# A change to a kernel

A Trainium2 kernel in raw Bass. Each change is traced through the code before it is run; then its result is given, and at the end why.

## The inputs

From the reference program:

~~~python
kernel_name = 'mk_adj_preln_d4_adj_256_5be0ea'
~~~

The reference program's inputs, by name, type and shape:

~~~text
x: float32 [4096, 256]
adj: int32 [4096, 4096]
L0_gnn_W: float32 [256, 256]
L0_gnn_a: float32 [4, 128]
L1_gnn_W: float32 [256, 256]
L1_gnn_a: float32 [512, 1]
L2_gnn_weights: float32 [4, 256, 64]
L2_gnn_biases: float32 [4, 64]
L2_gnn_phis: float32 [4, 128, 1]
L3_gnn_Wq: float32 [256, 256]
L3_gnn_bq: float32 [256]
L3_gnn_Wk: float32 [256, 256]
L3_gnn_bk: float32 [256]
L3_gnn_Wv: float32 [256, 256]
L3_gnn_bv: float32 [256]
~~~

## The kernel

This version passes the check below. Parts that the changes do not touch are left out, as marked.

~~~python
import concourse.bass as bass
from concourse import mybir
from contextlib import ExitStack
F32 = mybir.dt.float32
BF16 = mybir.dt.bfloat16
FP8 = mybir.dt.float8e4
I32 = mybir.dt.int32
I16 = mybir.dt.int16
ALU = mybir.AluOpType
ACT = mybir.ActivationFunctionType
AX = mybir.AxisListType.X
P = 128
N = 4096
D = 256
T = N // P
SLOTS = 24
KT = 10
EC = KT * P
FW = 1296
EPS = 1e-5
SEG = -1e38
HC = 6
HE = HC * P
HW = HE + 8
AHEAD = 4
GW = D + 8
REACH = 4900.0
DEEP = 5
RING = 8
LOW = 2 * (3 * D + 8) + (3 * D + 8) + 4 * 264 + 2 * D + 4 * P
class Layer:
    def __init__(self, n, heads, slope, big):
        self.n, self.heads, self.slope, self.big = n, heads, slope, big
        self.hd = D // heads
        self.ring = 5 if n == 3 else RING
        self.cols = 2 * D if n == 3 else D + heads
        self.row = D + heads + SLOTS // 2 if n == 0 else self.cols
LAYERS = [Layer(0, 4, 0.2, 1e30), Layer(1, 1, 0.01, 9e15), Layer(2, 4, 0.2, 1e9), Layer(3, 4, None, None)]
def wide(ap, axis, n):
    a = ap.unsqueeze(axis)
    shape = list(a.shape)
    shape[axis] = n
    return a.to_broadcast(shape)
class Steps:
    def __init__(self, sem):
        self.sem, self.n = sem, 0
    def up(self):
        self.n += 1
        return self.n
# ... lines 50 to 72 left out
LOADS = (3, 3, 5, 6)
class Dense:
    def __init__(self, nc, ctx, own, io):
        self.io = io
        sem = lambda n: ctx.enter_context(nc.semaphore("g_" + n))
# ... lines 78 to 80 left out
        sb = lambda n, s, d=F32: own.enter_context(nc.sbuf_tensor("d_" + n, s, d))
        dr = lambda n, s: nc.dram_tensor("d_" + n, s, F32).ap()
# ... lines 83 to 104 left out
        self.s = sb("s", [P, 4])
        self.xd = [io["x"]] + [dr(f"x{n}", [N, D]) for n in range(1, 4)] + [io["out"]]
        self.vd, self.hd = dr("vd", [N, D]), dr("hd", [N, D])
        self.sid, self.sjd = dr("sid", [N, 4]), dr("sjd", [4, N])
        self.qd, self.kd = dr("qd", [P, 2, N]), dr("kd", [P, 2, N])
        self.rd = dr("rd", [P, T])
    def parts(self, L):
        cols = 3 * D if L.n == 3 else D + 2 * L.heads
        return [(0, min(cols, 512), 1)] + ([(512, cols, 2)] if cols > 512 else [])
    def weight_steps(self, L):
        return 0 if L.n == 3 else (8 if L.n == 2 else 4)
    def project_steps(self, L):
        v = 6 + 1 + len(self.parts(L)) + (2 if L.n == 3 else 0)
        p = 1 + len(self.parts(L)) + (2 if L.n == 3 else 0)
        return v, p, {0: 3, 1: 4, 2: 3, 3: 3}[L.n]
    def mask_steps(self, L):
        return 9 if L.n == 3 else (3 if L.n == 2 else 2)
    def head_steps(self, L):
        return (8 if L.n == 3 else 3) + 2 + 8 + 2, (8 if L.n == 3 else 0) + 8 + 1
    def head_loads(self, L):
        return 0 if L.n == 3 else 1
    def attend_steps(self, L):
        v, p = self.head_steps(L)
        return (self.mask_steps(L) + 4 * v * (L.heads // 4) + (v if L.heads == 1 else 0) + self.end_steps(L),
                (8 if L.n == 3 else 0) + L.heads * p, L.heads + (1 if L.n == 0 else 0),
                1 + (1 if L.n in (2, 3) else 0) + (1 if L.n < 3 else 0) + L.heads * self.head_loads(L) + 1
                + (1 if L.n == 1 else 0))
    def end_steps(self, L):
        return {0: 3, 1: 2, 2: 1, 3: 1}[L.n]
    def gpsimd(self, e):
        e.memset(self.ident[:], 0.0).then_inc(self.made)
        e.wait_ge(self.made, 1)
        e.affine_select(out=self.ident[:], in_=self.ident[:], compare_op=ALU.not_equal, fill=1.0, base=0,
                        pattern=[[-1, P]], channel_multiplier=1).then_inc(self.made)
        e.memset(self.one[:], 1.0).then_inc(self.made)
        e.iota(self.rows_[:], [[P, T]], base=0, channel_multiplier=1,
               allow_small_or_imprecise_dtypes=True).then_inc(self.made)
        e.iota(self.cols[:], [[1, N]], base=0, channel_multiplier=0,
               allow_small_or_imprecise_dtypes=True).then_inc(self.made)
    def scalar(self, e):
# ... lines 145 to 150 left out
        for L in LAYERS:
# ... lines 152 to 155 left out
            with e.Fori(0, T) as i:
# ... lines 157 to 165 left out
                else:
                    H = L.heads
# ... lines 168 to 209 left out
    def vector(self, e):
# ... lines 211 to 214 left out
        for L in LAYERS:
            H, hd = L.heads, L.hd
            if L.n < 3:
                e.wait_ge(self.w_load, 16 * sum(LOADS[0:L.n + 1]))
                e.wait_ge(self.made, 5)
                for s in (1, 0):
                    dst = D + (H if s == 0 else 0)
                    e.wait_ge(self.vec, v0)
                    e.tensor_tensor(c16[:, 0:2 * D].rearrange("p (k n) -> p k n", k=2), wx[:, :, 0:D],
                                    wide(ab[:, s, :], 1, 2), ALU.mult).then_inc(self.vec)
                    e.wait_ge(self.vec, v0 + 1)
                    e.tensor_reduce(wx[:, :, dst:dst + H],
# ... lines 227 to 345 left out
                    m = e.transpose(ps[0][:, P * k:P * k + P], self.h[:, P * k:P * k + P], self.ident[:])
                m.then_inc(self.mat)
                e.wait_ge(self.vec, i * nv + (v0 + 7))
                for a, b, k in self.parts(L):
                    for c in range(2):
                        m = e.matmul(ps[k][:, 0:b - a], self.hT[:, c, :], self.wx[:, c, a:b], start=(c == 0),
                                     stop=(c == 1 and L.n < 2))
                    if L.n >= 2:
                        m = e.matmul(ps[k][:, 0:b - a], self.one[0:1, :], self.bx[0:1, a:b], start=False, stop=True)
                    m.then_inc(self.mat)
                if L.n == 3:
                    e.wait_ge(self.vec, i * nv + (v0 + 9))
                    for j in range(2):
                        for k in range(2):
                            at = D * j + P * k
                            m = e.transpose(ps[j % 2 + 3][:, P * k:P * k + P], self.pr[:, at:at + P], self.ident[:])
                        m.then_inc(self.mat)
            ld, v0, a0, p0 = ld + T, v0 + nv * T, a0 + T, p0 + np * T
            e.wait_ge(self.v_load, 16 * (5 if L.n == 3 else L.n + 1))
            av, ap, aa, al = self.attend_steps(L)
            with e.Fori(0, T) as i:
                if L.n == 3:
                    for g in range(8):
                        e.wait_ge(self.vec, i * av + (v0 + (1 if g < 2 else g)))
                        for k in range(4):
                            at = 512 * g + P * k
                            m = e.transpose(ps[3 + g % 2][:, P * k:P * k + P], c16[:, at:at + P], self.ident[:])
                        m.then_inc(self.mat)
                    e.wait_ge(self.load, i * (16 * al) + 16 * (ld + 3))
                v = v0 + self.mask_steps(L)
                for h in range(H):
                    if L.n == 3:
                        r = 64 * (h % 2)
                        for g in range(8):
                            e.wait_ge(self.vec, i * av + (v + max(0, g - 1)))
                            e.matmul(ps[5 + g % 2][:], self.qT[r:r + 64, h // 2, :],
                                     self.kt[r:r + 64, h // 2, 512 * g:512 * g + 512], start=True,
                                     stop=True).then_inc(self.mat)
                        v += 8
                    else:
                        v += 3
                    e.wait_ge(self.act, i * aa + (a0 + h + 1))
                    for g in range(8):
                        e.wait_ge(self.vec, i * av + (v + 2 + max(0, g - 1)))
                        for k in range(4):
                            at = 512 * g + P * k
                            m = e.transpose(ps[g % 2][:, P * k:P * k + P], c16[:, at:at + P], self.ident[:])
                        m.then_inc(self.mat)
                    v += 10
                    e.wait_ge(self.vec, i * av + v)
                    for k in range(T):
                        m = e.matmul(ps[2][:, 0:hd], a16[:, P * k:P * k + P], self.v[:, k, hd * h:hd * h + hd],
                                     start=(k == 0), stop=(k == T - 1))
                    m.then_inc(self.mat)
                    v += 2
            ld, v0, a0, p0 = ld + al * T, v0 + av * T, a0 + aa * T, p0 + ap * T
class Sparse:
    def __init__(self, nc, ctx, io, ps):
        self.io, self.ps = io, ps
        sem = lambda n: ctx.enter_context(nc.semaphore("s_" + n))
        two = lambda n: [sem(n + "0"), sem(n + "1")]
        self.v = sem("v")
        self.vs = Steps(self.v)
        self.made, self.copied = sem("made"), sem("copied")
        self.adj_in, self.x_in = [sem(f"adj{n}") for n in range(4)], [sem(f"x{n}") for n in range(8)]
        self.w_in, self.w_ok, self.bs_in, self.bs_ok = sem("w_in"), sem("w_ok"), sem("bs_in"), sem("bs_ok")
        self.gw_in, self.squared, self.normsq, self.rooted_w = sem("gw_in"), sem("sq"), sem("nsq"), sem("rw")
        self.shifted_w, self.conv, self.keyed = sem("sw"), sem("conv"), sem("keyed")
        self.piled, self.worded, self.found = sem("piled"), sem("worded"), sem("found")
        self.lists, self.lists_out, self.ruled, self.offset = sem("lists"), sem("lists_out"), sem("ruled"), sem("off")
        self.voted, self.votes, self.flagged, self.flag = sem("voted"), sem("votes"), sem("flagged"), sem("flag")
        self.iotas, self.begun, self.signed, self.spanned = sem("iotas"), sem("begun"), sem("signed"), sem("spanned")
        self.split, self.rowed, self.taken, self.listed = sem("split"), sem("rowed"), sem("taken"), sem("listed")
        self.rel_t, self.irt_ok, self.seg_ok, self.seg_in = sem("rel_t"), sem("irt"), sem("seg_ok"), sem("seg_in")
        self.var_ok, self.rooted, self.normed = sem("var"), sem("rooted"), sem("normed")
        self.hidden, self.turned, self.hT_ok = sem("hidden"), sem("turned"), sem("hT")
        self.projected, self.tabbed, self.tab_out, self.si_ok = sem("proj"), sem("tabbed"), two("tab"), sem("si")
        self.q_proj, self.q0_ok, self.r_ok, self.q1_ok = sem("q_proj"), sem("q0"), sem("r"), sem("q1")
        self.q2_ok, self.q_st, self.q_in, self.q_exp, self.q_mul = sem("q2"), sem("q_st"), two("q_in"), sem("qe"), sem("qm")
        self.gat, self.d0_in = [sem(f"gat{n}") for n in range(8)], two("d0")
        self.expanded, self.raw_ok, self.dotted = sem("expanded"), sem("raw"), sem("dotted")
        self.turned_raw, self.shifted, self.back, self.p_ok = sem("traw"), sem("shifted"), sem("back"), sem("p")
        self.ones_ok, self.weighed, self.staged, self.S_ok, self.agg = (sem(n) for n in ("one", "wei", "sta", "S", "agg"))
        self.evac, self.x_new, self.ex_in, self.ex_out = sem("evac"), sem("x_new"), sem("ex_in"), sem("ex_out")
        self.missed_ok, self.met_sum, self.sym_ok, self.sym = sem("missed"), sem("met"), sem("sym_ok"), sem("sym")
        self.ruler = sem("ruler")
        self.out = sem("out")
        dr = lambda n, s, d=F32: nc.dram_tensor("s_" + n, s, d).ap()
        self.flag_d, self.sym_d = dr("flag", [1, 1], I32), dr("sym", [1, 1], I32)
        self.seg_d = dr("segments", [T, FW], BF16)
        self.tab_d = [dr(f"tab{L.n}", [N, L.row]) for L in LAYERS]
        self.q_d = dr("q", [N, 3 * D], BF16)
        def sb(n, s, d=F32, c=ctx):
            return c.enter_context(nc.sbuf_tensor("s_" + n, s, d))
        self.ident, self.ones, self.identb = sb("ident", [P, P]), sb("ones", [P, P]), sb("identb", [P, P], BF16)
        self.xs = sb("xs", [P, T, D])
        self.ST = sb("ST", [P, T, EC], FP8)
        ji = sb("ji", [P, T * SLOTS])
        self.lst = ji[:].rearrange("p (t s) -> p t s", t=T)
        self.irel, self.idx = (ji[:, T * KT * n:T * KT * (n + 1)].rearrange("p (t k) -> p t k", t=T) for n in range(2))
        self.idx = self.idx.bitcast(I32)
        self.bs, self.onesb = sb("bs", [3, 3 * D], BF16), sb("onesb", [3, P], BF16)
        self.stat = sb("stat", [P, 64])
        self.deg = sb("deg", [P, T])
        self.si3 = sb("si", [P, T, 3, 4], BF16)
        self.sr = sb("sr", [P, 8])
        self.tmp = sb("tmp", [P, 3, 512])
        self.qs = sb("qs", [P, 2, 3 * D], BF16)
        self.qr = self.tmp[:, 0, :].rearrange("p (j d) -> p j d", j=2)
        self.em = self.tmp[:, 0, 0:D]
        early = self.qs[:].rearrange("p b n -> p (b n)").bitcast(F32)
        self.lst16 = early[:, 0:T * SLOTS // 2]
        self.met = self.qs[:].rearrange("p b n -> p (b n)")[:, 0:20 * SLOTS]
        self.small = early[:, 480:736].rearrange("p (s t) -> p s t", s=8)
        with ExitStack() as tables:
            s2 = lambda n, s, d=F32: sb(n, s, d, tables)
            self.wx, self.bx = s2("wx", [P, 2, 3 * D + 8]), s2("bx", [1, 3 * D + 8])
            self.tb = s2("tb", [P, 4 * 264])
            self.tbt = self.tb[:].rearrange("p (j n) -> p j n", j=4)
            self.hb = s2("hb", [P, 2, D])
            self.hT = s2("hT", [P, 2, 2, P])
            with ExitStack() as own:
                s2 = lambda n, s, d=F32: sb(n, s, d, own)
                self.adj = s2("adj", [P, 4, 8, 512], I32)
                self.a8 = s2("a8", [P, 2, 8, 512], FP8)
                self.bits_f, self.bits_i = s2("bits_f", [P, 8]), s2("bits_i", [P, 8], I32)
                self.bits = s2("bits", [P, 9], BF16)
                self.wrow_f, self.wrow = s2("wrow_f", [1, T, 9]), s2("wrow", [1, 9 * T], BF16)
                self.keys, self.piles = s2("keys", [P, 2, 4, 256]), s2("piles", [P, 2, 4, T])
                self.w24 = s2("w24", [P, 4, SLOTS])
                self.wi, self.wf, self.base = s2("wi", [P, 96], I32), s2("wf", [P, 96]), s2("base", [P, 96])
                self.rest = s2("rest", [P, 96])
                self.top, self.exp = s2("top", [P, 4, DEEP, SLOTS]), s2("exp", [P, 4, DEEP, SLOTS], I32)
                self.cand = s2("cand", [P, 4, DEEP * SLOTS])
                self.st4 = s2("st4", [P, 48])
                self.flat, self.flag_t = s2("flat", [P, T, SLOTS]), s2("flag_t", [P, 1], I32)
            with ExitStack() as own:
                s2 = lambda n, s, d=F32: sb(n, s, d, own)
                s2("under", [P, 6 * KT * LAYERS[0].row])
                self.rh = [s2("rh0", [P, T, 26], BF16), s2("rh1", [P, T, 26], BF16)]
                self.kk, self.jv = s2("kk", [P, 40]), s2("jv", [P, 40])
                self.eix, self.i24 = s2("eix", [P, KT]), s2("i24", [P, SLOTS])
                u = s2("u", [P, 2 * EC + T * 26 + 40 * 24 + 16])
                self.iotaE = u[:, 0:EC]
                self.sgn = u[:, EC:2 * EC].bitcast(BF16).rearrange("p (b n) -> p b n", b=2)
                self.rl = u[:, 2 * EC:2 * EC + T * 26].rearrange("p (t s) -> p t s", t=T)
                self.eq = u[:, 2 * EC + T * 26:2 * EC + T * 26 + 960].rearrange("p (c s) -> p c s", c=40)
                self.segb, self.seg = u[0:T, 0:FW // 2].bitcast(BF16), u[0:T, EC:EC + FW]
                self.irt = u[0:T, 2 * EC + T * 26 + 40 * 24 + 16 - EC:]
        with ExitStack() as own:
            s2 = lambda n, s, d=F32: sb(n, s, d, own)
            self.gb = s2("gb", [P, LOW + RING * KT * LAYERS[0].row])
            self.S = s2("S", [P, 4, 4, P])
            self.F = s2("F", [16, HE])
            self.d0 = s2("d0", [16, 2, HW], BF16)
            self.pw = s2("pw", [P, 2, 20])
            self.sc, self.sc2 = s2("sc", [P, 80]), s2("sc2", [P, 96])
            self.y = s2("y", [P, D])
            self.rc = s2("rc", [P, 2, 4])
            self.own, self.hit, self.missed = s2("own", [P, 2, 20]), s2("hit", [P, 20]), s2("missed", [P, 18])
    def bank(self, b, a=0, n=512):
        return self.ps[:, 512 * b + a:512 * b + a + n]
    def rows(self, L, t, n=1):
        size = KT * L.row
        at = (0 if L.n == 3 else LOW) + t % L.ring * size
        return self.gb[:, at:at + n * size].rearrange("p (t k w) -> p t k w", t=n, k=KT)
    def landed(self, L, t):
        return 16 * KT * ((12 + t // L.ring if L.n == 3 else 4 * L.n + t // 8) + 1)
    def stored(self, l, m):
        return 16 * (8 * l + m // 2 + 1)
    def pcols(self, L):
        return slice(D - 4, D) if L.n == 3 else slice(D, D + L.heads)
    def pair_p(self, L, n):
        return self.rows(L, 2 * n, 2)[:, :, :, self.pcols(L)].rearrange("p t k h -> p k t h")
    def tile_p(self, L, t):
        return self.rows(L, t)[:, 0, :, self.pcols(L)]
    def out_bank(self, L, t):
        w = 260 if L.n == 3 else D + L.heads
        o = self.bank(4 + t % 2, 0, w)
        return (o, o[:, 4:260], o[:, 0:4]) if L.n == 3 else (o, o[:, 0:D], o[:, D:w])
    def p_bank(self, L):
        return self.bank({0: 0, 2: 1, 3: 1}[L.n], 0, KT * 2 * L.heads).rearrange("p (k t h) -> p k t h", k=KT, t=2)
    def ramp(self):
        return self.bank(1, 128, P)
    def many(self, U):
        u = U % 3
        return min(4, KT - 4 * u), 4 * u
    def sp_dma(self, e, out, src, sem):
        e.dma_start(out, src, allow_slow_non_contiguous=True).then_inc(sem, 16)
    def sp_weights(self, e, L):
        ab = self.tmp[:, 0, :].rearrange("p (s n) -> p s n", s=2)
        for out, src in weight_loads(L, self.io, self.wx, self.bx, ab):
            self.sp_dma(e, out, src, self.w_in)
    def sp_look(self, e):
        io = self.io
        x = io["x"].rearrange("(t p) d -> p t d", p=P)
        self.sp_dma(e, self.xs[:, 0:4, :], x[:, 0:4, :], self.x_in[0])
        self.sp_weights(e, LAYERS[0])
        for q in range(32):
            if q % 4 == 2 and q < 30:
                g = q // 4 + 1
                self.sp_dma(e, self.xs[:, 4 * g:4 * g + 4, :], x[:, 4 * g:4 * g + 4, :], self.x_in[g])
            if q >= 4:
                e.wait_ge(self.conv, q - 3)
            s, r = q // 4, q % 4
            self.sp_dma(e, self.adj[:, r], io["adj"].rearrange("(b p) n -> p b n", p=P)[
                :, 8 * r:8 * r + 8, 512 * s:512 * s + 512], self.adj_in[r])
            if q == 4:
                for j, n in enumerate("qk"):
                    a = GW + D * j
                    self.sp_dma(e, self.wx[:, :, a:a + D], io["W" + n].rearrange("(k p) n -> p k n", p=P), self.gw_in)
                    self.sp_dma(e, self.bx[0:1, a:a + D], io["b" + n].unsqueeze(0), self.gw_in)
        e.wait_ge(self.lists, 1)
        self.sp_dma(e, self.tab_d[0].rearrange("(t p) d -> p t d", p=P)[:, :, D + 4:D + 4 + SLOTS // 2],
                    self.lst16.rearrange("p (t s) -> p t s", t=T), self.lists_out)
        e.wait_ge(self.flagged, 1)
        self.sp_dma(e, self.flag_d, self.flag_i(), self.flag)
    def flag_i(self):
        return self.flag_t[0:1, :]
    def sp_edges(self, e):
        e.wait_ge(self.seg_ok, 1)
        self.sp_dma(e, self.seg_d, self.segb, self.seg_in)
        e.wait_ge(self.seg_in, 16)
    def sp_d0(self, e, L, n):
        b, H, G = n % 2, L.heads, 16 * L.n + n
        if G >= 2:
            e.wait_ge(self.shifted, G - 1)
        for half in range(2):
            self.sp_dma(e, self.d0[half * 2 * H:(half + 1) * 2 * H, b, :],
                        wide(self.seg_d[2 * n:2 * n + 2, 512 * half:512 * half + HW], 1, H), self.d0_in[b])
    def sp_q_load(self, e, t):
        e.wait_ge(self.q_st, 16 * 16 if t < 2 else 16 * (t // 2 + 1))
        if t >= 2:
            e.wait_ge(self.q_exp, 5 * (t - 1))
        self.sp_dma(e, self.qs[:, t % 2, :], self.q_d[P * t:P * t + P, :], self.q_in[t % 2])
    def sp_q_store(self, e, m):
        e.wait_ge(self.q2_ok, m + 1)
        self.sp_dma(e, self.q_d.rearrange("(t p) d -> p t d", p=P)[:, 2 * m:2 * m + 2, :], self.qs[:], self.q_st)
    def sp_out(self, e, n):
        e.wait_ge(self.x_new, 64 + 2 * n + 2)
        self.sp_dma(e, self.io["out"].rearrange("(t p) d -> p t d", p=P)[:, 2 * n:2 * n + 2, :],
                    self.xs[:, 2 * n:2 * n + 2, :], self.out)
    def sp_layer(self, e, L, lo, hi):
        if lo == 0:
            self.sp_d0(e, L, 0)
            if L.n < 3:
                e.wait_ge(self.projected, T * (L.n + 1))
                self.sp_weights(e, LAYERS[L.n + 1])
            if L.n == 1:
                e.wait_ge(self.sym_ok, 1)
                self.sp_dma(e, self.sym_d, self.sym_i(), self.sym)
            if L.n == 2:
                e.wait_ge(self.bs_ok, 1)
                self.sp_dma(e, self.bs[1:2, :], self.bias_part(1), self.bs_in)
                e.wait_ge(self.bs_ok, 2)
                self.sp_dma(e, self.bs[2:3, :], self.bias_part(2), self.bs_in)
            if L.n == 3:
                for t in range(3):
                    self.sp_q_load(e, t)
        for n in range(lo, hi):
            if n < 15:
                self.sp_d0(e, L, n + 1)
            if L.n == 3:
                for t in range(2 * n + 3, min(2 * n + 5, T)):
                    self.sp_q_load(e, t)
            if L.n == 2 and n > 1:
                self.sp_q_store(e, n - 2)
            if L.n == 3:
                if n:
                    self.sp_out(e, n - 1)
        if hi == 16:
            if L.n == 2:
                self.sp_q_store(e, 14)
                self.sp_q_store(e, 15)
            if L.n == 3:
                self.sp_out(e, 15)
                e.wait_ge(self.out, 16 * 16)
    def gp_look(self, e):
        ident = self.ident
        e.memset(ident[:], 0.0).then_inc(self.made)
        e.wait_ge(self.made, 1)
        e.affine_select(out=ident[:], in_=ident[:], compare_op=ALU.not_equal, fill=1.0, base=0, pattern=[[-1, P]],
                        channel_multiplier=1).then_inc(self.made)
        e.memset(self.ones[:], 1.0).then_inc(self.made)
        e.iota(self.bits_f[:], [[-16, 8]], base=135, channel_multiplier=1,
               allow_small_or_imprecise_dtypes=True).then_inc(self.made)
        e.memset(self.wrow_f[:], 0.0).then_inc(self.made)
        bits = self.bits_f[:]
        e.wait_ge(self.made, 5)
        e.affine_select(out=bits, in_=bits, compare_op=ALU.is_ge, fill=0.0, base=0, pattern=[[-16, 8]],
                        channel_multiplier=1).then_inc(self.made)
        e.wait_ge(self.made, 6)
        e.affine_select(out=bits, in_=bits, compare_op=ALU.is_ge, fill=0.0, base=15, pattern=[[16, 8]],
                        channel_multiplier=-1).then_inc(self.made)
        e.iota(self.wrow_f[:, :, 0:8], [[8, T], [1, 8]], base=0, channel_multiplier=0,
               allow_small_or_imprecise_dtypes=True).then_inc(self.made)
        e.wait_ge(self.w_ok, 1)
        e.affine_select(out=self.tmp[:, 0, 0:P], in_=self.ones[:], compare_op=ALU.is_gt, fill=0.0, base=0,
                        pattern=[[1, P]], channel_multiplier=-1).then_inc(self.ruled)
        e.iota(self.small[:, 0, :], [[P, T]], base=1, channel_multiplier=1,
               allow_small_or_imprecise_dtypes=True).then_inc(self.ruled)
    def gp_edges(self, e):
        e.iota(self.iotaE, [[1, EC]], base=0, channel_multiplier=0,
               allow_small_or_imprecise_dtypes=True).then_inc(self.iotas)
        e.iota(self.eix[:], [[P, KT]], base=0, channel_multiplier=1,
               allow_small_or_imprecise_dtypes=True).then_inc(self.iotas)
        e.iota(self.i24[:], [[1, SLOTS]], base=0, channel_multiplier=0,
               allow_small_or_imprecise_dtypes=True).then_inc(self.iotas)
        e.iota(self.rl[:, :, 25:26], [[0, T]], base=1, channel_multiplier=1,
               allow_small_or_imprecise_dtypes=True).then_inc(self.iotas)
        e.iota(self.own[:, 0, :].rearrange("p (t k) -> p t k", t=2), [[P, 2], [0, KT]], base=0, channel_multiplier=0,
               allow_small_or_imprecise_dtypes=True).then_inc(self.iotas)
    def gp_gather(self, e, L, t):
        gb, s = self.rows(L, t), t % L.ring
        if L.n == 0:
            e.wait_ge(self.listed, t // 4 + 1)
            if t == 6:
                e.wait_ge(self.seg_in, 16)
        if t >= L.ring:
            e.wait_ge(self.agg, 3 * (T * L.n + t - L.ring + 1))
        for k in range(KT):
            e.indirect_dma_start(gb[:, 0, k, :], None, self.tab_d[L.n],
                                 bass.IndirectOffsetOnAxis(ap=self.idx[:, t, k:k + 1], axis=0)).then_inc(self.gat[s], 16)
    def gp_layer(self, e, L, lo, hi):
        if lo == 0:
            if L.n == 0:
                e.wait_ge(self.lists_out, 16)
            for b in range(2):
                e.wait_ge(self.tab_out[b], 16 * (24 + 16) if L.n == 3 else self.stored(L.n, 14 + b))
            if L.n == 3:
                e.wait_ge(self.q_proj, T)
            for t in range(L.ring):
                self.gp_gather(e, L, t)
        for t in range(2 * lo + L.ring, min(2 * hi + L.ring, T)):
            self.gp_gather(e, L, t)
    def act_look(self, e):
        e.wait_ge(self.made, 3)
        e.activation(self.onesb[:], self.ones[0:3, :], ACT.Copy).then_inc(self.copied)
        e.activation(self.identb[:], self.ident[:], ACT.Copy).then_inc(self.copied)
        e.wait_ge(self.shifted_w, 1)
        e.activation(self.bits[:, 0:8], self.bits_i[:].bitcast(F32), ACT.Copy).then_inc(self.copied)
        e.activation(self.bits[:, 8:9], self.ones[:, 0:1], ACT.Copy).then_inc(self.copied)
        e.wait_ge(self.made, 8)
        e.activation(self.wrow[:], self.wrow_f[:].rearrange("p r w -> p (r w)"), ACT.Copy).then_inc(self.copied)
        for q in range(32):
            s, r, m = q // 4, q % 4, q // 2
            e.wait_ge(self.adj_in[r], 16 * (s + 1))
            if q >= 2:
                e.wait_ge(self.piled, q - 1)
            e.activation(self.a8[:, q % 2], self.adj[:, r], ACT.Copy, saturate=False).then_inc(self.conv)
            if r == 0:
                if s:
                    self.act_keys(e, s - 1)
                e.wait_ge(self.var_ok, s + 1)
                e.activation(self.st4[:, 36:40], self.st4[:, 32:36], ACT.Sqrt).then_inc(self.rooted)
                if m:
                    self.act_turned(e, 0, m - 1)
            elif r == 2:
                self.act_turned(e, 0, m - 1)
            else:
                if m:
                    self.act_rows(e, 0, m - 1)
                self.act_hidden4(e, m)
            if q == 19:
                w = self.wx[:, :, GW:GW + 2 * D]
                e.wait_ge(self.gw_in, 64)
                e.activation(w, w, ACT.Square).then_inc(self.squared)
                e.wait_ge(self.normsq, 1)
                e.activation(w[0:1, 0, :], self.bank(5)[0:1, :], ACT.Sqrt, scale=256.0).then_inc(self.rooted_w)
        self.act_keys(e, 7)
        self.act_turned(e, 0, 15)
        self.act_rows(e, 0, 15)
    def act_keys(self, e, s):
        words = self.ps[:, 0:2048].rearrange("p (j n) -> p j n", j=4)[:, :, 0:9 * T].rearrange("p j (r w) -> p j r w", w=9)
        e.wait_ge(self.piled, 4 * s + 4)
        if s >= 2:
            e.wait_ge(self.worded, s - 1)
        e.activation(self.keys[:, s % 2].rearrange("p j (r w) -> p j r w", w=8), words[:, :, :, 0:8],
                     ACT.Copy).then_inc(self.keyed)
        e.activation(self.piles[:, s % 2], words[:, :, :, 8], ACT.Copy).then_inc(self.keyed)
    def act_hidden4(self, e, m):
        st = self.st4
        e.wait_ge(self.normed, m // 2 + 1)
        e.wait_ge(self.turned, m)
        for j in range(2):
            t = 2 * m + j
            e.activation(self.hb[:, j, :], self.xs[:, t, :], ACT.Relu, bias=st[:, 44 + t % 4:45 + t % 4],
                         scale=st[:, 40 + t % 4:41 + t % 4]).then_inc(self.hidden)
    def act_edges(self, e):
        e.wait_ge(self.iotas, 1)
        e.wait_ge(self.begun, 1)
        for t in range(T):
            if t > 1:
                e.wait_ge(self.spanned, t - 1)
            e.activation(self.sgn[:, t % 2, :], self.iotaE, ACT.Sign,
                         bias=self.small[:, 7, t:t + 1]).then_inc(self.signed)
    def act_root(self, e, l, m):
        st = self.stat
        e.wait_ge(self.var_ok, 16 * l - 8 + m + 1)
        e.activation(st[:, 18:20], st[:, 16:18], ACT.Sqrt).then_inc(self.rooted)
    def act_hidden(self, e, l, m):
        st = self.stat
        e.wait_ge(self.normed, 16 * l - 8 + m + 1)
        if l == 1:
            if m >= 2:
                e.wait_ge(self.tab_out[m % 2], self.stored(1, m - 2))
                e.wait_ge(self.si_ok, 16 + m - 1)
# ... lines 753 to 759 left out
    def act_turned(self, e, l, m):
        e.wait_ge(self.turned, 16 * l + m + 1)
        e.wait_ge(self.projected, T * l + 2 * m)
        if l == 3:
            e.wait_ge(self.q_proj, 2 * m)
        e.activation(self.hT[:].rearrange("p j k m -> p (j k m)"), self.bank(6), ACT.Copy).then_inc(self.hT_ok)
    def act_rows(self, e, l, m):
        L = LAYERS[l]
        H = L.heads
# ... lines 769 to 795 left out
    def act_q0(self, e, m):
        e.wait_ge(self.q_proj, 2 * m + 2)
        e.wait_ge(self.q_st, 16 * m)
        e.activation(self.qs[:, :, 0:D], self.bank(0).rearrange("p (j d) -> p j d", j=2), ACT.Copy,
                     scale=0.125).then_inc(self.q0_ok)
    def hw(self, m):
        return self.tmp[:, 1 + m % 2, :].rearrange("p (j d) -> p j d", j=2)
    def act_q1(self, e, m):
        e.wait_ge(self.r_ok, m + 1)
        e.activation(self.qs[:, :, D:2 * D], self.qr, ACT.Copy).then_inc(self.q1_ok)
    def act_stage(self, e, t):
        for U in range(3 * (3 * T + t), 3 * (3 * T + t) + 3):
            many, _ = self.many(U)
            e.wait_ge(self.staged, U - 9 * T + 1)
            e.wait_ge(self.agg, U - 3)
            e.activation(self.S[:, U % 4, 0:many, :].rearrange("p i n -> p (i n)"), self.bank(7, 0, P * many),
                         ACT.Copy).then_inc(self.S_ok)
    def act_exp_elu(self, e, t):
        e.wait_ge(self.ex_in, t + 1)
        e.activation(self.em, self.em, ACT.Exp).then_inc(self.ex_out)
    def act_double(self, e, n):
        raw = self.sc[:].rearrange("p (k n) -> p k n", k=KT)
        twice = self.sc2[:].rearrange("p (k s n) -> p k s n", k=HC, s=2)
        e.wait_ge(self.dotted, 10 * (n + 1))
        for s in range(2):
            m = e.activation(twice[:, :, s, :], raw[:, 4 * s:4 * s + HC, :], ACT.Copy)
        m.then_inc(self.raw_ok)
    def act_exp(self, e, L, n):
        H, G = L.heads, 16 * L.n + n
# ... lines 825 to 833 left out
        to = self.p_bank(L)
# ... lines 835 to 896 left out
    def vec_weights(self, e, L):
        wx, bx, tmp, vs, H = self.wx, self.bx, self.tmp, self.vs, L.heads
# ... lines 899 to 913 left out
        for s in (1, 0):
            dst = D + (H if s == 0 else 0)
            e.tensor_tensor(prod, wx[:, :, 0:D], wide(ab[:, s, :], 1, 2), ALU.mult).then_inc(self.v)
            e.wait_ge(self.v, vs.up())
            e.tensor_reduce(wx[:, :, dst:dst + H], prod.rearrange("p k (h d) -> p k h d", h=H), AX,
# ... lines 919 to 927 left out
    def bias_part(self, n):
        return self.tmp[0:1, n, 0:384].bitcast(BF16)
    def vec_stats(self, e, t):
        j, st = t % 2, self.stat
        e.bn_stats(st[:, 6 * j:6 * j + 6], self.xs[:, t, :]).then_inc(self.v)
        self.vs.up()
    def vec_var(self, e, l, m):
        st, vs = self.stat, self.vs
        mv = st[:, 12:16].rearrange("p (j s) -> p j s", j=2)
        e.wait_ge(self.v, vs.n)
        for j in range(2):
            e.bn_aggr(mv[:, j, :], st[:, 6 * j:6 * j + 6]).then_inc(self.v)
            vs.up()
        e.wait_ge(self.v, vs.n)
        e.tensor_scalar(st[:, 16:18], mv[:, :, 1], EPS, None, ALU.add).then_inc(self.var_ok)
    def vec_norm(self, e, l, m):
        st, vs = self.stat, self.vs
        mv = st[:, 12:16].rearrange("p (j s) -> p j s", j=2)
        e.wait_ge(self.rooted, 16 * l - 8 + m + 1)
        e.wait_ge(self.hidden, T * l + 2 * m)
        e.reciprocal(st[:, 20:22], st[:, 18:20]).then_inc(self.v)
        e.wait_ge(self.v, vs.up())
        e.scalar_tensor_tensor(st[:, 22:24], mv[:, :, 0], -1.0, st[:, 20:22], ALU.mult, ALU.mult).then_inc(self.normed)
    def vec_si(self, e, l, m):
        L, vs = LAYERS[l], self.vs
        H, a = L.heads, 2 * (m % 2)
# ... lines 954 to 967 left out
    def vec_r(self, e, m):
        e.wait_ge(self.q0_ok, m + 1)
        e.scalar_tensor_tensor(self.qr, self.bank(0).rearrange("p (j d) -> p j d", j=2), 0.125, self.qs[:, :, 0:D],
                               ALU.mult, ALU.subtract).then_inc(self.r_ok)
    def vec_q2(self, e, m):
        e.wait_ge(self.q1_ok, m + 1)
        e.tensor_tensor(self.qs[:, :, 2 * D:3 * D], self.qr, self.qs[:, :, D:2 * D], ALU.subtract).then_inc(self.q2_ok)
# ... lines 975 to 1025 left out
    def vec_words(self, e, s):
        e.wait_ge(self.keyed, 2 * s + 2)
        self.vec_largest(e, self.w24, self.keys[:, s % 2])
        e.tensor_reduce(self.deg[:, 4 * s:4 * s + 4], self.piles[:, s % 2], AX, ALU.add).then_inc(self.worded)
    def vec_decode(self, e, s):
        vs = self.vs
        K = self.w24[:].rearrange("p j n -> p (j n)")
# ... lines 1033 to 1054 left out
        e.wait_ge(self.v, vs.up())
        e.tensor_tensor(top[:], exp[:], wide(base.rearrange("p (j n) -> p j n", j=4), 2, DEEP), ALU.add).then_inc(self.v)
        e.wait_ge(self.v, vs.up())
        e.scalar_tensor_tensor(self.cand[:].rearrange("p j c -> p (j c)"), all_(exp[:]), 0.0, all_(top[:]), ALU.is_gt,
                               ALU.mult).then_inc(self.v)
        e.wait_ge(self.v, vs.up())
    def vec_pick(self, e, s):
        self.vec_largest(e, self.lst[:, 4 * s:4 * s + 4, :], self.cand)
# ... lines 1063 to 1078 left out
    def vec_decide(self, e):
# ... lines 1080 to 1087 left out
        e.wait_ge(self.ruled, 2)
        e.tensor_tensor(flat, lst, wide(sm[:, 0, :], 2, SLOTS), ALU.is_equal).then_inc(self.v)
        e.wait_ge(self.v, vs.up())
        e.tensor_reduce(sm[:, 2, :], flat, AX, ALU.add).then_inc(self.v)
# ... lines 1092 to 1110 left out
    def vec_span(self, e, t):
        sm = self.small
        e.wait_ge(self.signed, t + 1)
        e.scalar_tensor_tensor(self.ST[:, t, :], self.iotaE, sm[:, 6, t:t + 1], self.sgn[:, t % 2, :], ALU.is_lt,
                               ALU.is_equal, saturate=False).then_inc(self.spanned)
    def vec_edges(self, e):
# ... lines 1117 to 1126 left out
        e.wait_ge(self.v, vs.up())
        e.tensor_tensor(rh[1][:], rl, rh[0][:], ALU.subtract).then_inc(self.split)
        for t in range(4):
            self.vec_span(e, t)
        kk4 = self.kk[:].rearrange("p (j k) -> p j k", j=4)
        eq4 = self.eq.rearrange("p (j k) s -> p j k s", j=4)
        for g in range(8):
            h = g % 2
            for t in range(4 * g + 4, min(4 * g + 8, T)):
                self.vec_span(e, t)
            B = self.ps[:, 2048 * h:2048 * h + 2048].rearrange("p (j n) -> p j n", j=4)[:, :, 0:260].rearrange(
                "p j (k s) -> p j k s", k=KT)
            e.wait_ge(self.rowed, g + 1)
            e.wait_ge(self.split, 1)
            e.tensor_tensor(kk4, wide(self.eix[:], 1, 4), B[:, :, :, 24], ALU.subtract).then_inc(self.v)
            vs.up()
            e.tensor_copy(self.irel[:, 4 * g:4 * g + 4, :], B[:, :, :, 25]).then_inc(self.v)
            e.wait_ge(self.v, vs.up())
            e.tensor_tensor(self.eq, wide(self.i24[:], 1, 40), wide(self.kk[:], 2, SLOTS), ALU.is_equal).then_inc(self.v)
            e.wait_ge(self.v, vs.up())
            e.tensor_tensor(eq4, eq4, B[:, :, :, 0:24], ALU.mult).then_inc(self.taken)
            e.wait_ge(self.taken, g + 1)
            e.tensor_reduce(self.jv[:], self.eq, AX, ALU.add).then_inc(self.v)
            e.wait_ge(self.v, vs.up())
            e.tensor_scalar(self.idx[:, 4 * g:4 * g + 4, :].rearrange("p t k -> p (t k)"), self.jv[:], -1.0, 0.0,
                            ALU.add, ALU.max).then_inc(self.listed)
        seg, irt = self.seg, self.irt
        e.memset(seg, SEG).then_inc(self.v)
        vs.up()
        e.wait_ge(self.rel_t, 1)
        e.tensor_copy(irt, self.ps[0:T, 0:EC]).then_inc(self.irt_ok)
        e.wait_ge(self.irt_ok, 1)
        e.tensor_copy(self.ramp(), self.iotaE[:, 1:P + 1]).then_inc(self.ruler)
        e.wait_ge(self.irt_ok, 1)
        e.wait_ge(self.v, vs.n)
        e.tensor_tensor(seg[:, 1:EC], irt[:, 1:EC], irt[:, 0:EC - 1], ALU.not_equal).then_inc(self.v)
        e.wait_ge(self.v, vs.up())
        e.tensor_scalar(seg[:, 1:EC], seg[:, 1:EC], SEG, None, ALU.mult).then_inc(self.v)
        e.wait_ge(self.v, vs.up())
        e.tensor_copy(self.segb, seg).then_inc(self.seg_ok)
    def vec_scores(self, e, L, n):
        vs, H, G = self.vs, L.heads, 16 * L.n + n
        pv = self.pair_p(L, n)
        sc = self.sc[:, 0:KT * 2 * H].rearrange("p (k t h) -> p k t h", k=KT, t=2)
        raw = self.sc[:, 0:KT * 2 * H].rearrange("p (k n) -> p k n", k=KT)
        twice = self.sc2[:, 0:4 * HC * H].rearrange("p (k s n) -> p k s n", k=HC, s=2)
        sx = self.bank(3, 0, 3 * KT * 2 * H)
        e.wait_ge(self.expanded, G + 1)
        e.tensor_reduce(sc.rearrange("p k t h -> p (k t) h"), sx.rearrange("p (c s h) -> p c h s", c=KT * 2, s=3), AX,
                        ALU.add).then_inc(self.v)
        vs.up()
        for t in (2 * n, 2 * n + 1):
            e.wait_ge(self.gat[t % L.ring], self.landed(L, t))
        e.wait_ge(self.v, vs.n)
        e.tensor_tensor(sc, sc, pv, ALU.add).then_inc(self.v)
        e.wait_ge(self.v, vs.up())
        if G:
            e.wait_ge(self.turned_raw, G)
        for s in range(2):
            m = e.scalar_tensor_tensor(twice[:, :, s, :], raw[:, 4 * s:4 * s + HC, :], L.slope,
                                       raw[:, 4 * s:4 * s + HC, :], ALU.mult, ALU.max)
        m.then_inc(self.raw_ok)
        if L.n == 1:
            e.memset(pv, 1.0).then_inc(self.ones_ok)
    def vec_dots(self, e, t):
        L = LAYERS[3]
        sc = self.sc[:].rearrange("p (k t h) -> p k t h", k=KT, t=2)
        if t >= 2:
            e.wait_ge(self.raw_ok, 48 + t // 2)
        g4 = self.rows(L, t)
        e.wait_ge(self.gat[t % L.ring], self.landed(L, t))
        for c in range(6):
            x = 5 * t + c
            part = lambda x: self.tmp[:, x % 3, :].rearrange("p (k d) -> p k d", k=2)
            if c < 5:
                e.wait_ge(self.q_exp, x + 1)
                if x >= 3:
                    e.wait_ge(self.dotted, x - 2)
                e.tensor_tensor(part(x), self.bank((0, 6)[x % 2]).rearrange("p (k d) -> p k d", k=2),
                                g4[:, 0, 2 * c:2 * c + 2, 0:D], ALU.mult).then_inc(self.q_mul)
            if c:
                e.wait_ge(self.q_mul, x)
                e.tensor_reduce(sc[:, 2 * c - 2:2 * c, t % 2, :],
                                part(x - 1).rearrange("p k (h d) -> p k h d", h=4), AX, ALU.add).then_inc(self.dotted)
    def vec_shift(self, e, L, n):
        vs, H, G, b = self.vs, L.heads, 16 * L.n + n, n % 2
        pc = self.ps[0:4 * H, 1024:1024 + HE]
        F, d0 = self.F[0:4 * H, :], self.d0[0:4 * H, b, :]
        e.wait_ge(self.turned_raw, G + 1)
        e.wait_ge(self.d0_in[b], 32 * (G // 2 + 1))
        if G:
            e.wait_ge(self.back, G)
        e.tensor_tensor_scan(F, d0[:, 0:HE], pc, SEG, ALU.add, ALU.max).then_inc(self.v)
        e.wait_ge(self.v, vs.up())
        e.tensor_tensor_scan(F[:, ::-1], d0[:, HE:0:-1], F[:, ::-1], SEG, ALU.add, ALU.max).then_inc(self.v)
        e.wait_ge(self.v, vs.up())
        e.tensor_tensor(F, pc, F, ALU.subtract).then_inc(self.shifted)
    def vec_mutual(self, e, n):
        vs, L = self.vs, LAYERS[0]
        g16 = self.rows(L, 2 * n, 2).rearrange("p t k w -> p (t k) w").bitcast(I16)
        theirs = g16[:, :, 2 * (D + 4):2 * (D + 4) + SLOTS]
        met = self.met.rearrange("p (c s) -> p c s", c=20)
        irel = self.irel[:, 2 * n:2 * n + 2, :].rearrange("p t k -> p (t k)")
        own, hit = self.own[:, 1, :], self.hit[:]
        e.wait_ge(self.iotas, 5)
        e.scalar_tensor_tensor(own, irel, float(2 * P * n), self.own[:, 0, :], ALU.add, ALU.add).then_inc(self.v)
        e.wait_ge(self.v, vs.up())
        e.wait_ge(self.lists_out, 16)
        e.tensor_tensor(met, theirs, wide(own, 2, SLOTS), ALU.is_equal).then_inc(self.v)
        e.wait_ge(self.v, vs.up())
        e.tensor_reduce(hit, met, AX, ALU.add).then_inc(self.v)
        e.wait_ge(self.v, vs.up())
        e.scalar_tensor_tensor(hit, hit, -1.0, irel, ALU.add, ALU.mult).then_inc(self.v)
        e.wait_ge(self.v, vs.up())
        e.reduce_sum(self.missed[:, n:n + 1], hit, AX).then_inc(self.v)
        vs.up()
    def sym_i(self):
        return self.missed[0:1, 17:18].bitcast(I32)
    def vec_symmetric(self, e):
        e.wait_ge(self.v, self.vs.n)
        e.reduce_sum(self.missed[:, 16:17], self.missed[:, 0:16], AX).then_inc(self.missed_ok)
        e.wait_ge(self.met_sum, 1)
        e.tensor_scalar(self.sym_i(), self.bank(2, 0, 1)[0:1, :], 0.0, None, ALU.is_equal).then_inc(self.sym_ok)
    def vec_onehot(self, e, L, U):
        t, z, (many, k0) = U // 3 % T, U % 4, self.many(U)
        e.wait_ge(self.ruler, 1)
        if U >= 4:
            e.wait_ge(self.agg, U - 3)
        if L.n != 1:
            e.tensor_tensor(self.S[:, z, 0:many, :], wide(self.ramp(), 1, many), wide(self.irel[:, t, k0:k0 + many], 2, P),
                            ALU.is_equal).then_inc(self.S_ok)
            return
        e.wait_ge(self.p_ok, 2 * (16 + t // 2 + 1))
        for i in range(many):
            o = (k0 + i) * 2 + t % 2
            m = e.tensor_scalar(self.S[:, z, i, :], self.ramp(), self.irel[:, t, k0 + i:k0 + i + 1],
                                self.pw[:, t // 2 % 2, o:o + 1], ALU.is_equal, ALU.mult)
        m.then_inc(self.S_ok)
    def vec_weigh(self, e, L, t):
        H, v0 = L.heads, D if L.n == 3 else 0
        g4 = self.rows(L, t)
        vv = g4[:, 0, :, v0:v0 + D].rearrange("p k (h d) -> p k h d", h=H)
        p = self.p_bank(L)[:, :, t % 2, :]
        e.wait_ge(self.p_ok, 2 * (16 * L.n + t // 2) + 1)
        for u in range(3):
            k0, k1 = 4 * u, min(4 * u + 4, KT)
            if L.n < 3:
                self.vec_onehot(e, L, 3 * (T * L.n + t) + u)
            e.tensor_tensor(vv[:, k0:k1], vv[:, k0:k1], wide(p[:, k0:k1, :], 3, L.hd), ALU.mult).then_inc(self.weighed)
    def vec_finish(self, e, L, t):
        vs, H, g = self.vs, L.heads, T * L.n + t
        _, ov, op = self.out_bank(L, t)
        x, y, em = self.xs[:, t, :], self.y, self.em
        rc = self.rc[:, t % 2, 0:H]
        e.wait_ge(self.agg, 3 * g + 3)
        e.reciprocal(rc, op).then_inc(self.v)
        e.wait_ge(self.v, vs.up())
        if L.n == 1:
            e.scalar_tensor_tensor(x, ov, rc, x, ALU.mult, ALU.add).then_inc(self.evac)
            e.wait_ge(self.evac, g + 1)
            return
        e.tensor_tensor(y[:].rearrange("p (h d) -> p h d", h=H), ov.rearrange("p (h d) -> p h d", h=H),
                        wide(rc, 2, L.hd), ALU.mult).then_inc(self.evac)
        e.wait_ge(self.evac, g + 1)
        if L.n == 0:
            e.tensor_scalar(em, y[:], 0.0, None, ALU.min).then_inc(self.ex_in)
            e.scalar_tensor_tensor(x, y[:], 0.0, x, ALU.max, ALU.add).then_inc(self.v)
            e.wait_ge(self.v, vs.up())
            e.wait_ge(self.ex_out, t + 1)
            e.scalar_tensor_tensor(x, em, -1.0, x, ALU.add, ALU.add).then_inc(self.x_new)
        else:
            e.tensor_tensor(x, x, y[:], ALU.add).then_inc(self.x_new)
        e.wait_ge(self.x_new, T * max(L.n - 1, 0) + t + 1)
    def vec_layer(self, e, L, lo, hi):
        l = L.n + 1
        if lo == 0:
            if L.n == 1:
                self.vec_symmetric(e)
            if L.n < 3:
# ... lines 1306 to 1420 left out
    def pe_hidden(self, e, l, m):
        e.wait_ge(self.hidden, T * l + 2 * m + 2)
        e.wait_ge(self.hT_ok, 16 * l + m)
        for j in range(2):
            h = self.tbt[:, (2 * m + j) % 4, 0:D] if l == 1 else self.hb[:, j, :]
            for k in range(2):
                x = e.transpose(self.bank(6, D * j + P * k, P), h[:, P * k:P * k + P], self.ident[:])
        x.then_inc(self.turned)
# ... lines 1429 to 1448 left out
    def pe_q(self, e, m):
        e.wait_ge(self.r_ok, m)
        for j in range(2):
            o = self.bank(0, D * j, D)
            for k in range(2):
                e.matmul(o, self.hT[:, j, k, :], self.wx[:, k, 0:D], start=(k == 0), stop=False)
            e.matmul(o, self.onesb[:], self.bs[:, 0:D], start=False, stop=True).then_inc(self.q_proj)
    def pe_expand(self, e, L, n):
        H = L.heads
        sx = self.bank(3, 0, 3 * KT * 2 * H)
        e.wait_ge(self.si_ok, 16 * L.n + n + 1)
        for t in range(2):
            for k in range(KT):
                o = 3 * (k * 2 * H + t * H)
                m = e.matmul(sx[:, o:o + 3 * H].rearrange("p (s h) -> p s h", s=3),
                             self.ST[:, 2 * n + t, P * k:P * k + P], self.si3[:, 2 * n + t, :, 0:H], start=True, stop=True)
        m.then_inc(self.expanded)
    def pe_expand_q(self, e, x):
        t, c = x // 5, x % 5
        if c == 0:
            e.wait_ge(self.q_in[t % 2], 16 * (t // 2 + 1))
        if x >= 2:
            e.wait_ge(self.q_mul, x - 1)
        for i in range(2):
            for s in range(3):
                k = 2 * c + i
                m = e.matmul(self.bank((0, 6)[x % 2], D * i, D), self.ST[:, t, P * k:P * k + P],
                             self.qs[:, t % 2, D * s:D * s + D], start=(s == 0), stop=(s == 2))
        m.then_inc(self.q_exp)
    def pe_turn(self, e, L, n):
        H, G = L.heads, 16 * L.n + n
        pc = self.ps[0:4 * H, 1024:1024 + HE]
        twice = self.sc2[:, 0:4 * HC * H].rearrange("p (k n) -> p k n", k=HC)
        e.wait_ge(self.raw_ok, G + 1)
        e.wait_ge(self.p_ok, 2 * G)
        for k in range(HC):
            m = e.transpose(pc[:, P * k:P * k + P], twice[:, k, :], self.ident[:])
        m.then_inc(self.turned_raw)
    def pe_turn_back(self, e, L, n):
        H, G = L.heads, 16 * L.n + n
        pt, F = self.bank(2, 0, HC * 4 * H), self.F[0:4 * H, :]
        e.wait_ge(self.shifted, G + 1)
        for k in range(HC):
            m = e.transpose(pt[:, 4 * k * H:4 * (k + 1) * H], F[:, P * k:P * k + P], self.ident[0:4 * H, 0:4 * H])
        m.then_inc(self.back)
    def pe_stage(self, e, L, U):
        t, (many, k) = U // 3 % T, self.many(U)
        e.wait_ge(self.S_ok, U)
        for i in range(many):
            a = P * (k + i)
            m = e.matmul(self.bank(7, P * i, P), self.ST[:, t, a:a + P], self.identb[:], start=True, stop=True)
        m.then_inc(self.staged)
# ... lines 1501 to 1518 left out
    def pe_layer(self, e, L, lo, hi):
# ... lines 1520 to 1538 left out
        for n in range(lo, hi):
            U = 3 * (T * L.n + 2 * n)
# ... lines 1541 to 1569 left out
    def pe_tile(self, e, L, U):
        for i in range(3):
            self.pe_add(e, L, U + i)
# ... lines 1573 to 1590 left out
SPLIT = 4
def program(nc, x, adj, W0, a0, W1, a1, weights, biases, phis, Wq, bq, Wk, bk, Wv, bv, out):
    io = dict(x=x, adj=adj, W0=W0, a0=a0, W1=W1, a1=a1, weights=weights, biases=biases, phis=phis,
              Wq=Wq, bq=bq, Wk=Wk, bk=bk, Wv=Wv, bv=bv, out=out)
    with ExitStack() as ctx:
        ps = ctx.enter_context(nc.psum_tensor("ps", [P, 4096], F32))
# ... lines 1597 to 1599 left out
        halt = ctx.enter_context(nc.semaphore("halt"))
# ... lines 1601 to 1603 left out
        def chosen(e, sem, flag):
            e.wait_ge(sem, 16)
            return e.value_load(flag, min_val=0, max_val=1)
        @block.sync
        def _(e):
            s.sp_look(e)
            with e.If(chosen(e, s.flag, s.flag_d)):
                s.sp_edges(e)
                s.sp_layer(e, L0, 0, 16)
                s.sp_layer(e, L1, 0, SPLIT)
                with e.If(chosen(e, s.sym, s.sym_d)):
                    s.sp_layer(e, L1, SPLIT, 16)
                    s.sp_layer(e, L2, 0, 16)
                    s.sp_layer(e, L3, 0, 16)
# ... lines 1618 to 1703 left out
_INS = ["x", "adj", "L0_gnn_W", "L0_gnn_a", "L1_gnn_W", "L1_gnn_a", "L2_gnn_weights", "L2_gnn_biases", "L2_gnn_phis",
        "L3_gnn_Wq", "L3_gnn_bq", "L3_gnn_Wk", "L3_gnn_bk", "L3_gnn_Wv", "L3_gnn_bv"]
def kernel(**inputs):
# ... lines 1707 to 1712 left out
    for name in _INS:
        a = _np.ascontiguousarray(inputs[name])
        arrays[f"in_{name}_dram"] = a
        args.append(nc.dram_tensor(f"in_{name}_dram", a.shape, _mybir.dt.from_np(a.dtype), kind="ExternalInput").ap())
    args.append(nc.dram_tensor("out_0_dram", (4096, 256), _mybir.dt.float32, kind="ExternalOutput").ap())
# ... lines 1718 to 1721 left out
~~~

## The check

Each version is built for the chip and then run in the instruction-level simulator with its race detector on. The run must end, and the outputs must be finite and agree with the reference within bounds. A version can fail by a data race, a semaphore race, a deadlock, NaN or inf, wrong values, a read of memory that it has not written, or a refusal by the build. The simulator fills memory that was never written with NaN and refuses most reads of bytes that still belong to an earlier tile.

## Change 1, to the kernel above

~~~diff
--- before.py
+++ after.py
@@ -432,7 +432,7 @@
         self.out = sem("out")
         dr = lambda n, s, d=F32: nc.dram_tensor("s_" + n, s, d).ap()
         self.flag_d, self.sym_d = dr("flag", [1, 1], I32), dr("sym", [1, 1], I32)
-        self.seg_d = dr("segments", [T, FW], BF16)
+        self.seg_d = dr("segments", [2, T, HW], BF16)
         self.tab_d = [dr(f"tab{L.n}", [N, L.row]) for L in LAYERS]
         self.q_d = dr("q", [N, 3 * D], BF16)
         def sb(n, s, d=F32, c=ctx):
@@ -564,15 +564,14 @@
         return self.flag_t[0:1, :]
     def sp_edges(self, e):
         e.wait_ge(self.seg_ok, 1)
-        self.sp_dma(e, self.seg_d, self.segb, self.seg_in)
-        e.wait_ge(self.seg_in, 16)
+        for half in range(2):
+            self.sp_dma(e, self.seg_d[half], self.segb[:, 512 * half:512 * half + HW], self.seg_in)
+        e.wait_ge(self.seg_in, 32)
     def sp_d0(self, e, L, n):
         b, H, G = n % 2, L.heads, 16 * L.n + n
         if G >= 2:
             e.wait_ge(self.shifted, G - 1)
-        for half in range(2):
-            self.sp_dma(e, self.d0[half * 2 * H:(half + 1) * 2 * H, b, :],
-                        wide(self.seg_d[2 * n:2 * n + 2, 512 * half:512 * half + HW], 1, H), self.d0_in[b])
+        self.sp_dma(e, self.d0[0:4 * H, b, :], wide(self.seg_d[:, 2 * n:2 * n + 2, :], 2, H), self.d0_in[b])
     def sp_q_load(self, e, t):
         e.wait_ge(self.q_st, 16 * 16 if t < 2 else 16 * (t // 2 + 1))
         if t >= 2:
@@ -660,7 +659,7 @@
         if L.n == 0:
             e.wait_ge(self.listed, t // 4 + 1)
             if t == 6:
-                e.wait_ge(self.seg_in, 16)
+                e.wait_ge(self.seg_in, 32)
         if t >= L.ring:
             e.wait_ge(self.agg, 3 * (T * L.n + t - L.ring + 1))
         for k in range(KT):
@@ -1213,7 +1212,7 @@
         pc = self.ps[0:4 * H, 1024:1024 + HE]
         F, d0 = self.F[0:4 * H, :], self.d0[0:4 * H, b, :]
         e.wait_ge(self.turned_raw, G + 1)
-        e.wait_ge(self.d0_in[b], 32 * (G // 2 + 1))
+        e.wait_ge(self.d0_in[b], 16 * (G // 2 + 1))
         if G:
             e.wait_ge(self.back, G)
         e.tensor_tensor_scan(F, d0[:, 0:HE], pc, SEG, ALU.add, ALU.max).then_inc(self.v)
~~~

### Trace

1. The hunks, in order.
- `seg_d`: DRAM shape [T, FW] = [32, 1296] becomes [2, T, HW] = [2, 32, 776], BF16.
- `sp_edges`: one store of `segb` becomes two stores of 776-column windows. The wait on `seg_in` goes from 16 to 32.
- `sp_d0`: two loads per pair become one load into `d0[0:4H, b, :]` from a `wide(..., 2, H)` view. It touches `d0_in[b]`.
- `gp_gather`: the wait on `seg_in` at t == 6 goes from 16 to 32.
- `vec_shift`: the wait on `d0_in[b]` goes from 32·(G//2+1) to 16·(G//2+1).

2. Sizes. HC = 6, so HE = 6·128 = 768 and HW = 776. FW = 1296. `segb` is `u[0:T, 0:FW // 2].bitcast(BF16)`, which gives 648 fp32 words or 1296 bf16 columns. Half 0 takes columns 0:776 and half 1 takes 512:1288, and 1288 ≤ 1296. Each source window is [32, 776] and `seg_d[half]` is [32, 776], so the shapes agree.
SBUF does not grow, since only a DRAM tensor changes.

3. Are all bytes of both halves written before they are read? `e.memset(seg, SEG)` fills all 1296 columns, and `e.tensor_copy(self.segb, seg).then_inc(self.seg_ok)` converts them all. `sp_edges` waits for `seg_ok` at 1 before either store.
The two stores overlap in their SBUF source (columns 512:776) and not in DRAM. Two reads of the same bytes do no harm, and nothing is left unwritten.

4. `seg_in` values. Each store adds 16 through `sp_dma`, 32 in all. The SP queue waits for 32 before it goes on to `sp_layer`, so the full total means that both stores have landed. The Trainium skill's page on DMA says that an intermediate value does not tell which bytes landed. Only the full total is awaited here, by SP and by GpSimd.
Does the gather at t == 6 still protect `u`? `s2("under", [P, 6 * KT * LAYERS[0].row])` puts the later buffers above the first six ring slots, and the gather into slot 6 waits for `seg_in` 32, after `segb` has been read. The printed waits on `seg_in` are these two. Whether a left-out line also waits on it cannot be seen.

5. Row order in `d0`. Previously half h filled partitions 2H·h to 2H·h + 2H − 1 from a view [2, H, 776], so the partition was 2H·half + H·t + head.
Now `seg_d[:, 2n:2n+2, :]` is [2, 2, 776]. `wide(..., 2, H)` unsqueezes axis 2 and broadcasts to [2, 2, H, 776], ordered half, tile, head, column. Flattened, the row is half·2H + t·H + head, which is the same.
For n = 0 the rows are tiles 0 and 1; for n = 7, tiles 14 and 15; for n = 15, tiles 30 and 31. All are inside T = 32, so the values would be the intended ones.

6. `d0_in` values. G = 0 adds 16 to `d0_in[0]`, and the wait is 16·1. G = 1 adds 16 to `d0_in[1]`, with wait 16. G = 2 is the second load on semaphore 0, with wait 32. G = 32 (L.n 2, n 0) is the seventeenth, with wait 272. G = 63 is the 32nd on semaphore 1, with wait 512.
Can two loads on one semaphore be in flight together? `sp_d0` for G = 2 waits for `shifted` ≥ 1. That is set by `vec_shift` of G = 0, which had itself waited for all of its load. The buffer reuse and the semaphore are both closed by `e.wait_ge(self.shifted, G - 1)`. The two partition halves were formerly two DMAs and are now one, so no order is lost.

7. Is the single load a legal access pattern? Layer 0 has H = 4. The destination is [16, 776] with the partition as its first dim. The source in [step, count] form is [[24832, 2], [776, 2], [0, 4], [1, 776]], where 24832 = 32·776.
Do any source dims merge? Half and tile would merge only if 24832 = 2·776 = 1552, which is false. Tile with head has step 776 over a repeat of step 0, which does not merge. Head with column cannot merge either. The source remains four dims.

8. The previous form, per half, was [[1296, 2], [0, 4], [1, 776]], three dims, against a destination [8, 776]. The destination's partition dim and its 776 columns are two dims, so neither side has more than three.
In the new form the source has four dims. Nothing else in the printed transfers goes that far: the `adj` load is [128, 8, 512], the `xs` loads [128, 4, 256], the `lst16` store [128, 32, 12], the `q_d` store [128, 2, 768]. The largest is three dims.
The old code's loop over `half` kept exactly this transfer within three.

9. The question is whether the DMA builder accepts a four-dim pattern. The Trainium skill does not say what limit the builder of a plain DMA sets. The printed code never asks it for four unmergeable dims. A builder that must match the destination against a broadcast source in a bounded number of dims would refuse this transfer. The refusal would come at layer 0, n = 0, because H = 4 is the first call. For layer 1, H = 1, the head dim drops out and three dims remain.
This stays open on the page and is the one point where the new operand leaves the shapes shown to work.

10. Remaining checks on that load. Its descriptor count is small: 16 rows of 1552 bytes. The repeated source is a broadcast, which the Trainium skill's DMA page allows, and every destination element is named once. Reads stay inside [2, 32, 776].
`vec_shift` reads `d0[:, 0:HE]` and `d0[:, HE:0:-1]`, columns 0 to 768, all loaded.
No PSUM bank and no other engine's neighbours are touched.

11. Weighing. Values, both semaphore counts, buffer reuse and initialisation all close on printed lines. The riskiest new access is the layer 0 load with the source [2, 2, 4, 776], which cannot be reduced below four dims. If the builder's transfers are limited to three dims, as the shapes of all other printed transfers suggest, the build would refuse the kernel before anything runs. If four dims are accepted, nothing else found would stop the version. The forecast leans to a refusal by the build, with a pass as the main alternative.

Verdict before the run: the build refuses it (chance of passing: 35 in 100).

### Result

The version was refused by the build.

~~~text
ValueError: Unable to balance aps with more than 3 dims for APs s_d0 and s_segments with shapes [16, 1, 1, 776] and [2, 2, 4, 776]; aps [[1552, 16], [1, 1], [1, 1], [1, 776]] and [[24832, 2], [776, 2], [0, 4], [1, 776]]
  line 1611, in _: s.sp_layer(e, L0, 0, 16)
  line 589, in sp_layer: self.sp_d0(e, L, 0)
  line 574, in sp_d0: self.sp_dma(e, self.d0[0:4 * H, b, :], wide(self.seg_d[:, 2 * n:2 * n + 2, :], 2, H), self.d0_in[b])
  line 534, in sp_dma: e.dma_start(out, src, allow_slow_non_contiguous=True).then_inc(sem, 16)
~~~

## Trying a fix

Steps 7 to 9 found it: the source `[[24832, 2], [776, 2], [0, 4], [1, 776]]` from `s_segments` exceeds the message's 3 dims. Storing each pair's four half-and-tile rows 776 apart merges the first two into `[776, 4]` and keeps the single load.

~~~diff
--- before.py
+++ after.py
@@ -433,5 +433,5 @@
         dr = lambda n, s, d=F32: nc.dram_tensor("s_" + n, s, d).ap()
         self.flag_d, self.sym_d = dr("flag", [1, 1], I32), dr("sym", [1, 1], I32)
-        self.seg_d = dr("segments", [2, T, HW], BF16)
+        self.seg_d = dr("segments", [T // 2, 4, HW], BF16)
         self.tab_d = [dr(f"tab{L.n}", [N, L.row]) for L in LAYERS]
         self.q_d = dr("q", [N, 3 * D], BF16)
@@ -566,5 +566,5 @@
         e.wait_ge(self.seg_ok, 1)
         for half in range(2):
-            self.sp_dma(e, self.seg_d[half], self.segb[:, 512 * half:512 * half + HW], self.seg_in)
+            self.sp_dma(e, self.seg_d[:, 2 * half:2 * half + 2, :], self.segb[:, 512 * half:512 * half + HW], self.seg_in)
         e.wait_ge(self.seg_in, 32)
     def sp_d0(self, e, L, n):
@@ -572,5 +572,5 @@
         if G >= 2:
             e.wait_ge(self.shifted, G - 1)
-        self.sp_dma(e, self.d0[0:4 * H, b, :], wide(self.seg_d[:, 2 * n:2 * n + 2, :], 2, H), self.d0_in[b])
+        self.sp_dma(e, self.d0[0:4 * H, b, :], wide(self.seg_d[n], 1, H), self.d0_in[b])
     def sp_q_load(self, e, t):
         e.wait_ge(self.q_st, 16 * 16 if t < 2 else 16 * (t // 2 + 1))
~~~

The layer 0 source becomes `[4, 4, 776]` against `[16, 776]`, the form of the old `[2, 4, 776]` against `[8, 776]`. Row order stays half, tile, head, and both semaphore totals stay. The new risk is the store: `segb`'s 32 partitions must be matched to `[16, 2, 776]`, three dims. The old loads matched an SBUF destination's partitions to a source of three dims alike, so a pass is likely. Chance of passing: 85 in 100.

The patched version passed the check.

The run confirms that the store into `[16, 2, 776]` and the three-dim load both build, and that the values hold; the patched version was not run on a chip. The patch cures the fault for the check. It gives up no part of the change: one load per pair stays, with both semaphore totals unchanged. The printed lines show no other place to mend.

## Why change 1 failed

The deciding rule is the one that the builder's message states: it does not balance two access patterns that need more than three dims. Neighbouring dims merge only where their steps chain, and a broadcast step of 0 does not chain with its neighbours here. Before the change, the loop over `half` in `sp_d0` kept the half out of the pattern, so tile, head and column were the whole source.

On a chip. The build refuses this version, so no program exists and nothing reaches a chip.

The trace in hindsight. The forecast was right, and by the right cause. Steps 7 and 8 decided it: the pattern derived there is the one that the build refused, and the three-dim old form explains why the earlier loads built. Step 9 inferred the limit from the shapes of the other transfers; the message now supplies it and settles that doubt. Its remark that layer 1, with H = 1, drops to three dims was not tested, as the build stopped in layer 0. Step 5's row order and the semaphore counts of steps 4 and 6 are supported by the patched version, which keeps them and passes.

To carry over. When a change adds a dim to either side of a DMA, as folding two DMAs into one can do, write out the [step, count] list of each side, merge only neighbours whose steps chain, and compare what remains with the builder's three-dim limit for balancing.
